# A change to a kernel

A Trainium2 kernel in Tile for eight cores. Each change is traced through the code before it is run; then its result is given, and at the end why.

## The inputs

From the reference program:

~~~python
kernel_name = 'mk_adj_preln_d1_adj_r2_5b83a6'
_drawn_inputs = setup_float32
def setup_float32(seed: int=0):
    np.random.seed(seed)
    _w = jnp.asarray
    def _rec_inputs():
        import jax
        import jax.numpy as jnp
        _gk = jax.random.key(0)
        x = 0.0001732 + 1 * jax.random.normal(jax.random.fold_in(_gk, 1), (5120, 64), jnp.float32)
        _a = jax.random.bernoulli(jax.random.fold_in(_gk, 2), 0.000390625, (5120, 5120))
        _af = _a.astype(jnp.float32)
        _af = _af * jax.random.uniform(jax.random.fold_in(_gk, 3), (5120, 5120), jnp.float32, 0.05, 0.02)
        adj = _af
        return (x, adj)
    x, adj = _rec_inputs()
    def _L0_gnn_setup():
        import jax, jax.numpy as jnp
        import numpy as np
        N_USERS = 2048
        N_ITEMS = 3072
        EMB = 64
        LN_EPS = 1e-05
        key = jax.random.key(0)
        ks = jax.random.split(key, 10)
        N = N_USERS + N_ITEMS
        ego = jax.random.normal(ks[0], (N, EMB), jnp.float32)
        adj = (jax.random.uniform(ks[1], (N, N), jnp.float32) < 0.01).astype(jnp.float32) * 0.02
        xav = float(np.sqrt(6.0 / (EMB + EMB)))
        W_u = jax.random.uniform(ks[2], (EMB, EMB), jnp.float32, -xav, xav)
        W_i = jax.random.uniform(ks[3], (EMB, EMB), jnp.float32, -xav, xav)
        diag_u = jax.random.uniform(ks[4], (N_USERS,), jnp.float32, 0.99, 1.01)
        diag_i = jax.random.uniform(ks[5], (N_ITEMS,), jnp.float32, 0.99, 1.01)
        par_u = jax.random.uniform(ks[6], (2,), jnp.float32, 0.0, 0.99)
        par_i = jax.random.uniform(ks[7], (2,), jnp.float32, 0.0, 0.99)
        ln_gamma = jnp.ones((EMB,), jnp.float32)
        ln_beta = jnp.zeros((EMB,), jnp.float32)
        return {'ego_embeddings': ego, 'adj': adj, 'W_u': W_u, 'diag_u': diag_u, 'par_u': par_u, 'W_i': W_i, 'diag_i': diag_i, 'par_i': par_i, 'ln_gamma': ln_gamma, 'ln_beta': ln_beta}
    _L0_gnn_all = _L0_gnn_setup()
    _L0_gnn_in = {k: v for k, v in _L0_gnn_all.items() if k in ('W_u', 'diag_u', 'par_u', 'W_i', 'diag_i', 'par_i', 'ln_gamma', 'ln_beta')}
    del _L0_gnn_all
    return {'x': x, 'adj': adj, 'L0_gnn_W_u': _L0_gnn_in['W_u'], 'L0_gnn_diag_u': _L0_gnn_in['diag_u'], 'L0_gnn_par_u': _L0_gnn_in['par_u'], 'L0_gnn_W_i': _L0_gnn_in['W_i'], 'L0_gnn_diag_i': _L0_gnn_in['diag_i'], 'L0_gnn_par_i': _L0_gnn_in['par_i'], 'L0_gnn_ln_gamma': _L0_gnn_in['ln_gamma'], 'L0_gnn_ln_beta': _L0_gnn_in['ln_beta']}
def setup_float32(seed=0):
    import zlib
    import numpy as np
    out = dict(_drawn_inputs(seed))
    spreads = {'L0_gnn_ln_gamma': (1.0, 0.2), 'L0_gnn_ln_beta': (0.0, 0.1)}
    factors = {'L0_gnn_diag_u': 8.0, 'L0_gnn_W_i': 4.257, 'L0_gnn_diag_i': 8.0}
    for name, (base, spread) in spreads.items():
        noise = np.random.default_rng([zlib.crc32(name.encode()), seed]).standard_normal(out[name].shape)
        drawn = base * np.exp(spread * noise) if base else spread * noise
        out[name] = jnp.asarray(drawn.astype(out[name].dtype))
    for name, factor in factors.items():
        out[name] = (out[name] * factor).astype(out[name].dtype)
    return out
def setup_inputs():
    return {k: jnp.asarray(v).astype(jnp.bfloat16) for k, v in setup_float32(0).items()}
~~~

## The kernel

This version passes the check below.

~~~python
from contextlib import ExitStack
import concourse.bass as bass
import concourse.tile as tile
from concourse import mybir
from concourse.masks import make_identity
F32 = mybir.dt.float32
BF = mybir.dt.bfloat16
ALU = mybir.AluOpType
ACTF = mybir.ActivationFunctionType
ET = mybir.EngineType
EPS = 1e-5
GROUP = [list(range(8))]
GCOLS = [(0, 384), (384, 256)]
def input_shard_spec():
    return {"adj": (None, ("core_a", "core_b", "hbm"))}
def kernel(tc, ins, outs):
    nc = tc.nc
    V, S, P, T = nc.vector, nc.scalar, nc.gpsimd, nc.tensor
    x, adj, out = ins["x"], ins["adj"], outs[0]
    def items(t):
        return t[2048:5120, :].rearrange("(p r m) f -> p r m f", p=128, r=8)
    def users(t):
        return t[0:2048, :].rearrange("(p r m) f -> p r m f", p=128, r=8)
    pid_s = nc.scalar.partition_id()
    pid_v = nc.vector.partition_id()
    stack = ExitStack()
    with tc.sbuf_pool(name="sb", bufs=1) as sp, tc.psum_pool(name="ps", bufs=1) as pp, \
            tc.manual_schedule(engines={ET.PE, ET.Activation, ET.DVE, ET.Pool, ET.SP}):
        E = sp.tile([128, 8, 320], BF, name="E")
        snd = [[sp.tile([128, 8, 128], BF, name=f"snd{g}{c}") for c in range(2 + g)] for g in range(2)]
        rcv = [[sp.tile([128, 8, 128], BF, name=f"rcv{g}{c}") for c in range(2 + g)] for g in range(2)]
        FI = sp.tile([128, 8, 192], BF, name="FI")
        FU = sp.tile([128, 8, 128], BF, name="FU")
        cc = stack.enter_context(tc.collective(
            replica_groups=GROUP, shared_outs=[E[:], *[t[:] for g in rcv for t in g], FI[:], FU[:]], sems=8))
        X6 = sp.tile([128, 6, 64], BF, name="X6")
        X = X6[:, 1:6, :]
        AI = [[sp.tile([128, 6, cw], BF, name=f"AI{g}{u}") for u in range(4)] for g, (c0, cw) in enumerate(GCOLS)]
        AU = [[sp.tile([128, 4, cw], BF, name=f"AU{g}{u}") for u in range(4)] for g, (c0, cw) in enumerate(GCOLS)]
        def load(t, view, m, g, u, split):
            c0, cw = GCOLS[g]
            rows = view[:, 2 * u:2 * u + 2, :, c0:c0 + cw].rearrange("p r m c -> p (r m) c")
            ends = [0, *split, 2 * m]
            for lo, hi in zip(ends, ends[1:]):
                nc.sync.dma_start(out=t[:, lo:hi, :], in_=rows[:, lo:hi, :])
        def load_items(g, u):
            load(AI[g][u], items(adj), 3, g, u, (3,) if (g, u) == (0, 3) else ())
        def load_users(g, u):
            load(AU[g][u], users(adj), 2, g, u, (2, 3) if (g, u) == (1, 3) else ())
        load_users(0, 0)
        load_users(0, 1)
        rows4 = x[2047:5119, :].rearrange("(p r m) f -> p r (m f)", p=128, r=8)
        rows4 = bass.AP(tensor=rows4.tensor, offset=rows4.offset, ap=[*rows4.ap[:2], [1, 256]])
        S.dma_start(out=X6[:, 0:4, :], in_=rows4[:, bass.ds(pid_s, 1), :])
        S.dma_start(out=X[:, 3:5, :], in_=users(x).rearrange("p r m f -> p r (m f)")[:, bass.ds(pid_s, 1), :])
        W = sp.tile([64, 2, 64], BF, name="W")
        Ws = sp.tile([64, 2, 64], BF, name="Ws")
        par = sp.tile([1, 4], BF, name="par")
        one = sp.tile([1, 64], BF, name="one")
        par64 = sp.tile([64, 2, 2], F32, name="par64")
        aa = sp.tile([64, 2], F32, name="aa")
        DI = sp.tile([128, 8, 3], BF, name="DI")
        DU = sp.tile([128, 8, 2], BF, name="DU")
        gam = sp.tile([128, 64], BF, name="gam")
        bet = sp.tile([128, 64], BF, name="bet")
        gate = sp.tile([1, 1], BF, name="gate")
        epsb = sp.tile([128, 1], F32, name="epsb")
        warm = sp.tile([128, 1], F32, name="warm")
        nc.sync.dma_start(out=DI[:], in_=ins["L0_gnn_diag_i"][:].rearrange("(p r m) -> p r m", p=128, r=8))
        nc.sync.dma_start(out=DU[:], in_=ins["L0_gnn_diag_u"][:].rearrange("(p r m) -> p r m", p=128, r=8))
        load_items(0, 0)
        S.dma_start(out=W[:, 0, :], in_=ins["L0_gnn_W_i"][:, :])
        load_items(0, 1)
        load_users(0, 2)
        load_users(0, 3)
        zz = sp.tile([128, 512], BF, name="zz")
        V.memset(zz[:], 0.0)
        V.memset(epsb[:], EPS)
        V.memset(warm[:], 1.0)
        S.activation(warm[:], warm[:], ACTF.Abs_reciprocal_sqrt)
        ident = sp.tile([128, 128], BF, name="ident")
        make_identity(nc, ident[:])
        P.memset(one[:], 1.0)
        P.dma_start(out=par[:, 0:2], in_=ins["L0_gnn_par_i"][:].partition_broadcast(1))
        P.dma_start(out=par[:, 2:4], in_=ins["L0_gnn_par_u"][:].partition_broadcast(1))
        P.dma_start(out=W[:, 1, :], in_=ins["L0_gnn_W_u"][:, :])
        sel = sp.tile([128, 4, 4, 32], BF, name="sel")
        cen = sp.tile([128, 128], BF, name="cen")
        V.tensor_copy(cen[:], ident[:])
        for a in range(2):
            blk = cen[64 * a:64 * a + 64, 64 * a:64 * a + 64]
            V.tensor_scalar(blk, blk, -1.0 / 64, None, op0=ALU.add)
        cen2 = sp.tile([128, 64], BF, name="cen2")
        id2 = sp.tile([128, 64], BF, name="id2")
        V.tensor_tensor(id2[:], ident[:, 0:64], ident[:, 64:128], op=ALU.add)
        V.tensor_scalar(cen2[:], id2[:], -1.0 / 64, None, op0=ALU.add)
        def bank(tag, dt=F32, bufs=1):
            return pp.tile([128, 512 if dt == F32 else 1024], dt, name=tag, tag=tag, bufs=bufs)
        DT = [sp.tile([128, cw // 64, 40, 64], BF, name=f"DT{g}") for g, (c0, cw) in enumerate(GCOLS)]
        TS = [sp.tile([128, 3 - g, 64], BF, name=f"TS{g}") for g in range(2)]
        TQ = [[sp.tile([128, 2, 64], BF, name=f"TQ{k}{b}") for b in range(2)] for k in range(5)]
        def tr(A, g, u, lo, hi):
            V.transpose(DT[g][:].bitcast(F32).rearrange("p b (r m) i -> p r m b i", m=5)[:, 2 * u:2 * u + 2, lo:hi],
                        A.bitcast(F32).rearrange("p (r m) (b j) -> p r m b j", r=2, j=32))
        def tr_items(g, u):
            tr(AI[g][u][:], g, u, 0, 3)
        def tr_users(g, u):
            tr(AU[g][u][:], g, u, 3, 5)
        def s1(g, u, kind, first=False, last=False):
            nblk = 3 - g
            t = XB[3][:, 256:384] if g else XB[3][:, 0:192]
            for r in range(2):
                for mi in range(3 if kind == "i" else 2):
                    m = mi if kind == "i" else 3 + mi
                    src = AI[g][u][:, 3 * r + mi, :] if kind == "i" else AU[g][u][:, 2 * r + mi, :]
                    for k in range(nblk):
                        T.matmul(t[:, 64 * k:64 * k + 64], lhsT=src[:, 128 * k:128 * k + 128], rhs=E[:, 2 * u + r, 64 * m:64 * m + 64],
                                 start=(first and r + mi + k == 0), stop=last, skip_group_check=True)
        def replicate_t(g, before=None):
            nblk = 3 - g
            t = XB[3][:, 256:384] if g else XB[3][:, 0:192]
            for lo, hi in [(0, 1), (1, nblk)]:
                S.copy(TS[g][:, lo:hi].rearrange("p k f -> p (k f)"), t[:, 64 * lo:64 * hi])
            if before:
                before()
            for k in range(nblk):
                q4 = [(HB[2 * k + b2] if g else XB[k])[:, 256 + 128 * b2:384 + 128 * b2] for b2 in range(2)]
                for b2 in range(2):
                    for s in range(2):
                        T.matmul(q4[b2][:, 64 * s:64 * s + 64], lhsT=sel[:, 2 * b2 + s, :, :].rearrange("p q j -> p (q j)"),
                                 rhs=TS[g][:, k, :], start=(g == 0), stop=True, skip_group_check=True)
                for b2 in range(2):
                    (V.tensor_copy if g * b2 else S.copy)(TQ[3 * g + k][b2][:].rearrange("p c f -> p (c f)"), q4[b2])
        def s2(g, B, col, slots, steps, start=False):
            single = slots == (2,)
            order = [(i, h) for i in range(len(steps)) for h in range(2)]
            if single:
                order.sort(key=lambda ih: (ih[0] + ih[1], ih[1]))
            for i, h in order:
                k, b2, s = steps[i]
                for q in range(4):
                    bb = h if single else b2
                    mv = DT[g][32 * q:32 * q + 32, 2 * k + bb].rearrange("p (d m) (i s) -> p s m d i", m=5, s=2)[:, s]
                    m0 = slots[0] if single else slots[0] + h
                    mv = mv[:, m0:m0 + 4:3] if len(slots) == 4 else mv[:, m0]
                    T.matmul(B[q][64 * h:64 * h + 64, col:col + (512 if len(slots) == 4 else 256)],
                             lhsT=TQ[3 * g + k][bb][32 * q:32 * q + 32, s, :], rhs=mv, start=(start and i == 0), stop=True,
                             skip_group_check=True)
        def steps(ks, b2s=(0, 1)):
            return [(k, b2, s) for k in ks for b2 in b2s for s in range(2)]
        def keep_warm(n, tag="X3", cols=512):
            wb = bank(tag)
            for _ in range(n):
                T.matmul(wb[:, 0:cols], lhsT=ident[:], rhs=zz[:, 0:cols], start=True, stop=True)
        st = sp.tile([128, 5, 6], F32, name="st")
        mv5 = sp.tile([128, 5, 2], F32, name="mv5")
        rs = sp.tile([128, 5], F32, name="rs")
        Dv = sp.tile([128, 5], F32, name="Dv")
        xr = sp.tile([128, 5, 64], BF, name="xr")
        dh = sp.tile([128, 5, 64], BF, name="dh")
        dhT = sp.tile([64, 5, 128], BF, name="dhT")
        e = sp.tile([128, 320], BF, name="e")
        tr_users(0, 0)
        for Dx, lo, hi in [(DI, 0, 3), (DU, 3, 5)]:
            V.tensor_copy(Dv[:, lo:hi], Dx[:, bass.ds(pid_v, 1), :].rearrange("p a m -> p (a m)"))
        for m in range(5):
            V.bn_stats(st[:, m, :], X[:, m, :])
        for m in range(5):
            V.bn_aggr(mv5[:, m, :], st[:, m, :])
        for m in range(5):
            V.tensor_scalar(xr[:, m, :], X[:, m, :], mv5[:, m, 0:1], 0.0, op0=ALU.subtract, op1=ALU.max)
        V.tensor_tensor(dh[:], xr[:], Dv[:].unsqueeze(2).broadcast_to([128, 5, 64]), op=ALU.mult)
        S.activation(rs[:], mv5[:, :, 1], ACTF.Abs_reciprocal_sqrt, bias=epsb[:, 0:1])
        keep_warm(16)
        parp = bank("X2")
        T.matmul(parp[0:64, 0:4], lhsT=one[:], rhs=par[:], start=True, stop=True)
        S.copy(par64[:].rearrange("p a b -> p (a b)"), parp[0:64, 0:4])
        P.tensor_tensor(aa[:], par64[:, :, 0], par64[:, :, 1], op=ALU.mult)
        P.tensor_tensor(Ws[:], W[:], aa[:].unsqueeze(2).broadcast_to([64, 2, 64]), op=ALU.mult)
        tpe = bank("X1", BF)
        for m in range(5):
            T.transpose(tpe[0:64, 128 * m:128 * m + 128], dh[:, m, :], ident[:])
        V.tensor_copy(dhT[:, 0:3, :].rearrange("p a f -> p (a f)"), tpe[0:64, 0:384])
        S.copy(dhT[:, 3:5, :].rearrange("p a f -> p (a f)"), tpe[0:64, 384:640])
        ep = bank("X0")
        T.matmul(ep[:, 0:320], lhsT=ident[:], rhs=xr[:].rearrange("p a f -> p (a f)"), start=True, stop=False,
                 skip_group_check=True)
        for m in range(5):
            T.matmul(ep[:, 64 * m:64 * m + 64], lhsT=dhT[:, m, :], rhs=Ws[:, 0 if m < 3 else 1, :], start=False, stop=True,
                     skip_group_check=True)
        V.tensor_tensor(e[:].rearrange("p (m f) -> p m f", m=5), ep[:, 0:320].rearrange("p (m f) -> p m f", m=5),
                        rs[:].unsqueeze(2).broadcast_to([128, 5, 64]), op=ALU.mult)
        inc = cc.remote_dma_broadcast_einops(E[:], e[:], remote_sem=cc.sems[0], repeat="R p f -> S p R f")
        cc.wait_inc(cc.sems[0], inc, acquire=[E[:]])
        V.tensor_copy(AI[0][2][0:1, 0, 0:1], e[0:1, 0:1])
        load_items(0, 2)
        load_items(0, 3)
        for u in range(4):
            load_items(1, u)
            load_users(1, u)
        nc.sync.dma_start(out=gam[:], in_=ins["L0_gnn_ln_gamma"][:].partition_broadcast(128))
        nc.sync.dma_start(out=bet[:], in_=ins["L0_gnn_ln_beta"][:].partition_broadcast(128))
        for b2 in range(2):
            for s in range(2):
                src = ident[:, 64 * b2:64 * b2 + 64].rearrange("p (j s) -> p s j", s=2)[:, s, :]
                P.tensor_copy(sel[:, 2 * b2 + s, :, :], src.unsqueeze(1).broadcast_to([128, 4, 32]))
        base = sp.tile([128, 5, 64], F32, name="base")
        P.tensor_tensor(base[:], xr[:], rs[:].unsqueeze(2).broadcast_to([128, 5, 64]), op=ALU.mult)
        P.tensor_tensor(base[:], base[:], X, op=ALU.add)
        tr_users(0, 1)
        tr_items(0, 0)
        tr_items(0, 1)
        keep_warm(138, cols=44)
        HB = [bank(f"H{q}") for q in range(4)]
        XB = [bank(f"X{q}") for q in range(4)]
        def evacuate(g, c, B, col, engines):
            for q in range(4):
                engines[q % len(engines)](snd[g][c][:, :, 32 * q:32 * q + 32],
                                          B[q][:, col:col + 256].rearrange("p (d i) -> p d i", d=8))
        def exchange(g, c, k):
            return cc.remote_dma_broadcast_einops(rcv[g][c][:], snd[g][c][:], remote_sem=cc.sems[k],
                                                  rearrange="R p S f -> S p R f")
        def ship(c, B, col, k):
            evacuate(1, c, B, col, [V.tensor_copy, S.copy])
            cc.wait_inc(cc.sems[k], exchange(1, c, k), acquire=[rcv[1][c][:]])
        s1(0, 0, "u", first=True)
        s1(0, 1, "u")
        s1(0, 0, "i")
        s1(0, 1, "i")
        for u in range(2, 4):
            tr_users(0, u)
            s1(0, u, "u")
        for u in range(2, 4):
            tr_items(0, u)
            s1(0, u, "i", last=(u == 3))
        replicate_t(0)
        s2(0, HB, 0, (0, 1, 3, 4), steps([0, 1]) + steps([2], [0]), start=True)
        s2(0, HB, 256, (3, 4), steps([2], [1]))
        s2(0, XB, 0, (2,), steps([0, 1, 2], [0]), start=True)
        evacuate(0, 0, HB, 0, [S.copy])
        P.tensor_copy(gate[:], AI[1][3][0:1, 0, 0:1])
        cc.wait_inc(cc.sems[7], exchange(0, 0, 7), acquire=[rcv[0][0][:]])
        evacuate(0, 1, HB, 256, [S.copy])
        cc.wait_inc(cc.sems[1], exchange(0, 1, 1), acquire=[rcv[0][1][:]])
        P.tensor_tensor(base[:], base[:], bet[:].unsqueeze(1).broadcast_to([128, 5, 64]), op=ALU.add)
        for u in range(4):
            tr_items(1, u)
            s1(1, u, "i")
            tr_users(1, u)
            s1(1, u, "u", last=(u == 3))
        half = [sp.tile([128, 4 >> k, 128], BF, name=f"half{k}") for k in range(3)]
        def halve(k):
            src = half[k - 1] if k else rcv[0][0]
            V.tensor_tensor(half[k][:], src[:, 0:4 >> k, :], src[:, 4 >> k:8 >> k, :], op=ALU.add)
        replicate_t(1, lambda: s2(0, HB, 0, (0, 1), steps([2], [1]), start=True))
        halve(0)
        halve(1)
        s2(1, XB, 0, (2,), steps([0, 1], [0]))
        ship(2, XB, 0, 4)
        halve(2)
        s2(1, HB, 0, (0, 1), steps([0, 1]))
        ship(0, HB, 0, 2)
        s2(1, XB, 256, (3, 4), steps([0, 1]), start=True)
        ship(1, XB, 256, 3)
        fb = [bank(f"H{q}") for q in range(4)]
        F = [fb[0][:, 0:64], fb[1][:, 0:64], fb[3][:, 64:128], fb[2][:, 0:64], fb[3][:, 0:64]]
        def total(g, c, F=F):
            parts = [half[2][:, 0, :]] if (g, c) == (0, 0) else [rcv[g][c][:, r, :] for r in range(8)]
            for r, part in enumerate(parts):
                flags = dict(start=(r == 0 and (g == 0 or c == 2)), stop=(g * r == 7), skip_group_check=True)
                if c == 2:
                    T.matmul(F[2], lhsT=part, rhs=cen2[:], **flags)
                else:
                    for a in range(2):
                        T.matmul(F[3 * c + a], lhsT=part[64 * a:64 * a + 64, :], rhs=cen[64 * a:64 * a + 64, 64 * a:64 * a + 64], **flags)
        va = sp.tile([128, 5], F32, name="va")
        ra = sp.tile([128, 5], F32, name="ra")
        junk = sp.tile([128, 64], F32, name="junk")
        yn = sp.tile([128, 5, 64], F32, name="yn")
        Y = sp.tile([128, 5, 64], BF, name="Y")
        def send(m):
            dst, c, k = (FI, m, 5) if m < 3 else (FU, m - 3, 6)
            return cc.remote_dma_broadcast_einops(dst[:, :, 64 * c:64 * c + 64], Y[:, m, :], remote_sem=cc.sems[k],
                                                  repeat="R p f -> S p R f")
        def var(m):
            S.activation(junk[:], F[m], ACTF.Square, scale=0.125, accum_out=va[:, m:m + 1])
        def rstd(m, v):
            S.activation(ra[:, m:m + 1], v, ACTF.Abs_reciprocal_sqrt, bias=epsb[:, 0:1])
        def gain(m, F=F):
            V.tensor_tensor(yn[:, m, :], F[m], gam[:], op=ALU.mult)
        def finish(m):
            V.scalar_tensor_tensor(Y[:, m, :], yn[:, m, :], ra[:, m:m + 1], base[:, m, :], op0=ALU.mult, op1=ALU.add)
            return send(m)
        def finish_pair(m):
            bs = sp.tile([128, 6], F32, name="bs")
            bm = sp.tile([128, 2], F32, name="bm")
            V.bn_stats(bs[:], F[m + 1])
            var(m)
            rstd(m, va[:, m:m + 1])
            gain(m, F2)
            V.bn_aggr(bm[:], bs[:])
            gain(m + 1, F2)
            rstd(m + 1, bm[:, 1:2])
            return [finish(m), finish(m + 1)]
        total(1, 2)
        var(2)
        rstd(2, va[:, 2:3])
        gain(2)
        inc = [finish(2)]
        total(0, 0)
        total(1, 0)
        F2 = [bank(f"X{q}")[:, 0:64] for q in range(2)]
        total(0, 0, F2)
        total(1, 0, F2)
        inc += finish_pair(0)
        total(0, 1)
        total(1, 1)
        gain(4)
        for m in range(3, 5):
            var(m)
            rstd(m, va[:, m:m + 1])
        gain(3)
        inc += [finish(3), finish(4)]
        cc.wait_inc(cc.sems[5], sum(inc[:3]), acquire=[FI[:]])
        cc.wait_inc(cc.sems[6], sum(inc[3:]), acquire=[FU[:]])
        stack.close()
        nc.sync.dma_start(out=items(out), in_=FI[:].rearrange("p r (m f) -> p r m f", f=64))
        nc.scalar.dma_start(out=users(out), in_=FU[:].rearrange("p r (m f) -> p r m f", f=64))
~~~

## The check

Each version is built for the chip and then run in the instruction-level simulator with its race detector on. The run must end, and the outputs must be finite and agree with the reference within bounds. A version can fail by a data race, a semaphore race, a deadlock, NaN or inf, wrong values, a read of memory that it has not written, or a refusal by the build. The simulator fills memory that was never written with NaN and refuses most reads of bytes that still belong to an earlier tile. Tile gives a tile its slot at its first write; tiles of one tag take their slots in the order in which the code first writes them, while other ready work may be reordered; a deadlock over slots is found when the kernel is built.

## Change 1, to the kernel above

~~~diff
--- before.py
+++ after.py
@@ -221,7 +221,7 @@
             return cc.remote_dma_broadcast_einops(rcv[g][c][:], snd[g][c][:], remote_sem=cc.sems[k],
                                                   rearrange="R p S f -> S p R f")
         def ship(c, B, col, k):
-            evacuate(1, c, B, col, [V.tensor_copy, S.copy])
+            evacuate(1, c, B, col, [V.tensor_copy, S.copy, P.tensor_copy, S.copy])
             cc.wait_inc(cc.sems[k], exchange(1, c, k), acquire=[rcv[1][c][:]])
         s1(0, 0, "u", first=True)
         s1(0, 1, "u")
~~~

### Trace

1. The diff has one hunk, inside `ship`. The engine list given to `evacuate` grows from `[V.tensor_copy, S.copy]` to `[V.tensor_copy, S.copy, P.tensor_copy, S.copy]`. It touches the source `B[q][:, col:col+256]`, the destination `snd[1][c][:, :, 32*q:32*q+32]`, and the engine chosen for each q. No shape, tag, semaphore or index changes.

2. Engine choice by hand. `engines[q % len(engines)]` with a list of length 2 gave q=0 V, q=1 S, q=2 V, q=3 S. With length 4 it gives q=0 V, q=1 S, q=2 P, q=3 S. So exactly one copy per call moves, q=2, from `nc.vector` to `nc.gpsimd`, since `P` is bound by `V, S, P, T = nc.vector, nc.scalar, nc.gpsimd, nc.tensor`.

3. Which memory does the q=2 source live in? The calls are `ship(2, XB, 0, 4)`, `ship(0, HB, 0, 2)` and `ship(1, XB, 256, 3)`. `XB = [bank(f"X{q}") for q in range(4)]` and `HB = [bank(f"H{q}") for q in range(4)]`. `bank` returns `pp.tile([128, 512 ...], dt, ...)`, and `pp` is `tc.psum_pool(name="ps", bufs=1)`. So `B[2]` is the tile with tag X2 or H2, 512 fp32 values, one 2 KiB PSUM bank. It must be PSUM also because `s2` writes it with `T.matmul(B[q][64 * h:...`, and the tensor engine writes only PSUM.

4. Is a Pool copy with a PSUM source legal? The new instruction is `P.tensor_copy(snd[1][2][:, :, 64:96], XB[2][:, 0:256].rearrange("p (d i) -> p d i", d=8))`. The Trainium skill's PSUM page states that GpSimd can neither read nor write PSUM, and that an operation of that engine with a PSUM operand fails the back end's verifier. The operand is static, and nothing in the code copies it into SBUF first. The instruction is therefore not allowed on its engine.

5. Does any other Pool instruction in the kernel read PSUM, which would cast doubt on that reading? `P.tensor_tensor(aa[:], par64...)` reads `par64`, an SBUF tile filled from `parp` by `S.copy`. `P.tensor_tensor(Ws[:], W[:], aa...)` reads SBUF. `P.tensor_copy(sel...)` reads `ident`, SBUF. `P.tensor_copy(gate[:], AI[1][3]...)` reads SBUF. Both `base` operations read `xr`, `rs`, `X`, `bet`, all in `sp`. Notably, `par` is taken through `par64` by the scalar engine before Pool multiplies it. The changed line would be the only Pool access to PSUM.

6. Could the engine be re-picked elsewhere? `P.tensor_copy` names the engine explicitly; `nc.any` is not used. The context also lists `ET.Pool` under `tc.manual_schedule`. No line in the kernel redirects the copy.

7. Shapes of the moved copy: the destination is [128, 8, 32] BF and the source [128, 8, 32] F32, equal counts, with a cast. Those were the same on the vector engine, so shape and dtype add no second fault.

8. Would ordering fail earlier? The three other quarters stay on V and S. `exchange(1, c, k)` sends `snd[1][c][:]` whole, so it depends on all four writers, Pool included; Tile derives that from accesses to `snd`. On Pool's queue the previous instruction is the `base` add with `bet`, which depends on the `bet` load and on the earlier `base` adds; neither waits on `ship`. No cycle arises through `bet`: it is loaded by `nc.sync` and comes from DRAM. Any run-time difference would in any case come after construction of the instruction.

9. Which trip meets the fault first? `ship(2, XB, 0, 4)` is called first, after `s2(1, XB, 0, (2,), ...)`; its q=2 copy reads XB[2]. The two later calls repeat it with HB[2] and XB[2] at column 256. The fault is in every build, on every schedule, independent of data.

10. Weighing. The only new PSUM access is a GpSimd read of a bank, certain in all three calls. Ordering, shapes and slots show no competing fault, and none could be met before the instruction is created or verified. The forecast is a refusal at build because the operand lies in memory that this engine cannot reach.

Verdict before the run: the build refuses it (chance of passing: 2 in 100).

### Result

The version was refused by the build.

~~~text
ValueError: I-900 (InstTensorCopy): ins[0], tensor 'X2_439', is in PSUM, which the Pool engine (nc.gpsimd) cannot read or write, and the compiler refuses it. Issue this instruction on nc.vector or nc.scalar, or give it a tensor in SBUF
~~~

## Trying a fix

Step 4 already found this fault. The message's InstTensorCopy I-900 is its Pool copy, most likely the first call's, and ins[0], 'X2_439', is the bank tagged X2, XB[2]. The number 439 is the build's own. Pool needs an SBUF source.

~~~diff
--- before.py
+++ after.py
@@ -222,5 +222,9 @@
                                                   rearrange="R p S f -> S p R f")
         def ship(c, B, col, k):
-            evacuate(1, c, B, col, [V.tensor_copy, S.copy, P.tensor_copy, S.copy])
+            mid = sp.tile([128, 8, 32], BF, name=f"mid{c}")
+            def by_pool(dst, src):
+                S.copy(mid[:], src)
+                P.tensor_copy(dst, mid[:])
+            evacuate(1, c, B, col, [V.tensor_copy, S.copy, by_pool, S.copy])
             cc.wait_inc(cc.sems[k], exchange(1, c, k), acquire=[rcv[1][c][:]])
         s1(0, 0, "u", first=True)
~~~

The scalar engine now reads the bank for q=2, and Pool copies only from SBUF into snd, so the quarter stays off the vector engine. The values are rounded to BF once, and the second copy is exact. Three tiles of 512 bytes per partition are added, each used by one call, so no slot is reused. The exchange still follows all writers of snd. The remaining risk is Pool's queue order, where no cycle is visible. Chance of passing: 94 in 100.

The patched version passed the check.

The run confirms that Pool can write its quarter of `snd` once its source is in SBUF, in all three `ship` calls; the patched version was not run on a chip. The patch cures the fault and keeps Pool's copy. It gives up the direct copy: the scalar engine now reads three of the four banks per call, and Pool's copy waits for one of those reads.

## Why change 1 failed

The rule that decides the case is that the Pool engine can neither read nor write PSUM; the Trainium skill's PSUM page states it. Before the change, the list `[V.tensor_copy, S.copy]` protected these lines: `evacuate` could pick only the vector and scalar engines, and both may read PSUM.

On a chip. The build refuses this version, so no program exists and nothing reaches a chip.

The trace in hindsight. The forecast was right. Steps 2 to 4 decided it, and step 9 named the first `ship` call as the first to meet the fault, which the message fits.

Step 5 miscounts in "Both `base` operations": the code has three Pool operations on `base`, a multiply of `xr` by `rs`, an add of `X` and an add of `bet`. Step 8's "earlier `base` adds" are likewise one multiply and one add. Its "previous instruction" on Pool's queue, the add of `bet`, fits only the first `ship` call: in the two later calls, an earlier call's Pool copy stands in between. All three have only SBUF operands, so they do not weaken step 5's conclusion.

The result settles the doubt of step 6, whether the copy could be moved to another engine: it was refused as issued on `nc.gpsimd`. The refused build could not test step 8. The patched version, with a Pool copy still among the writers of `snd`, passed without a deadlock, which agrees with that step's finding of no cycle.

To carry over. When a copy is moved to `nc.gpsimd` through a list of engines, work out which index lands on it and trace that operand back to its pool: a tile from a PSUM pool cannot be read or written there.
